# Layer-1 key projection of the context moved ahead of layer 0's routed experts, on the tensor and scalar engines

A Trainium2 kernel in raw Bass, reviewed for correctness before it was run.

## The reference

~~~python
import numpy as np
import jax
import jax.numpy as jnp
def _softmax(x, axis=-1):
    return jax.nn.softmax(x, axis=axis)
def _gelu(x):
    return jax.nn.gelu(x, approximate=True)
def _silu(x):
    return jax.nn.silu(x)
def _sigmoid(x):
    return jax.nn.sigmoid(x)
def _layernorm(x, axis=-1, eps=1e-05):
    m = jnp.mean(x, axis=axis, keepdims=True)
    v = jnp.var(x, axis=axis, keepdims=True)
    return (x - m) / jnp.sqrt(v + eps)
def _scatter_add(tgt, idx, src, axis=0):
    return tgt.at[idx].add(src)
def _segment_sum(src, seg, n):
    return jax.ops.segment_sum(src, seg, n)
kernel_name = 'mk_flamingo_gated_d2_seqx_r8_b286d2'
def setup_inputs(seed: int=0):
    np.random.seed(seed)
    _w = jnp.asarray
    def _rec_inputs():
        import jax
        import jax.numpy as jnp
        _rk = jax.random.key(seed)
        x = -0.0002928 + 1 * jax.random.normal(jax.random.fold_in(_rk, 1), (4, 256, 128), jnp.float32)
        _lenS = 256 - jax.random.randint(jax.random.fold_in(_rk, 7), (4,), 0, max(1, 256 // 4) + 1, jnp.int32)
        _lenS2 = 512 - jax.random.randint(jax.random.fold_in(_rk, 8), (4,), 0, max(1, 512 // 4) + 1, jnp.int32)
        _ctx_512P = jax.random.normal(jax.random.fold_in(_rk, 11), (4, 16, 64), jnp.float32)
        _ctx_512c = jax.random.dirichlet(jax.random.fold_in(_rk, 511), 0.3 * jnp.ones((16,), jnp.float32), (4, 512))
        _ctx_512t = jnp.einsum('bsk,bkd->bsd', _ctx_512c, _ctx_512P)
        _ctx_512t = _ctx_512t * jax.lax.rsqrt(jnp.mean(jnp.square(_ctx_512t)) + 1e-12) * 0.953939
        ctx_512 = 0.00222621 + 0.99962 * (_ctx_512t + 0.3 * jax.random.normal(jax.random.fold_in(_rk, 611), (4, 512, 64), jnp.float32))
        _g = jax.random.normal(jax.random.fold_in(_rk, 9001), (2, 2), jnp.float32)
        _g = jnp.sign(_g) * jnp.maximum(jnp.abs(_g), 1.0) + (_g == 0) * 1.0
        g_xattn = _g[0]
        g_ffn = _g[1]
        return (x, ctx_512, g_xattn, g_ffn)
    x, ctx_512, g_xattn, g_ffn = _rec_inputs()
    def _L0_xattn_setup():
        import jax, jax.numpy as jnp
        import numpy as np
        B, T, TC, C, CC, H = (2, 256, 64, 128, 64, 16)
        D = C // H
        def _heads(t):
            b, l, _ = t.shape
            return t.reshape(b, l, H, D).transpose(0, 2, 1, 3)
        key = jax.random.key(seed)
        ks = jax.random.split(key, 18)
        w = lambda k, i, o: jax.random.normal(k, (i, o), jnp.float32) / np.sqrt(i).astype(np.float32)
        return {'x': jax.random.normal(ks[0], (B, T, C), jnp.float32), 'cross_input': jax.random.normal(ks[1], (B, TC, CC), jnp.float32), 'Wk': w(ks[2], C, C), 'bk': jnp.zeros((C,), jnp.float32), 'Wq': w(ks[3], C, C), 'bq': jnp.zeros((C,), jnp.float32), 'Wv': w(ks[4], C, C), 'bv': jnp.zeros((C,), jnp.float32), 'Wck': w(ks[5], CC, C), 'bck': jnp.zeros((C,), jnp.float32), 'Wcq': w(ks[6], C, C), 'bcq': jnp.zeros((C,), jnp.float32), 'Wcv': w(ks[7], CC, C), 'bcv': jnp.zeros((C,), jnp.float32), 'Wp': w(ks[8], C, C), 'bp': jnp.zeros((C,), jnp.float32)}
    _L0_xattn_all = _L0_xattn_setup()
    _L0_xattn_in = {k: v for k, v in _L0_xattn_all.items() if k in ('Wk', 'bk', 'Wq', 'bq', 'Wv', 'bv', 'Wck', 'bck', 'Wcq', 'bcq', 'Wcv', 'bcv', 'Wp', 'bp')}
    del _L0_xattn_all
    def _L0_ffn_setup():
        import jax, jax.numpy as jnp
        import numpy as np
        TOP_K = 2
        CAPACITY_FACTOR = 1.25
        def _moe_forward(x, gate_w, wi_gate, wi_up, wo):
            B, S, D = x.shape
            E = wi_gate.shape[0]
            N = B * S
            capacity = max(int(N / E * CAPACITY_FACTOR), 1)
            x_flat = x.reshape(N, D)
            router_logits = x_flat @ gate_w.T
            router_probs = jax.nn.softmax(router_logits, axis=-1)
            top_k_probs, top_k_idx = jax.lax.top_k(router_probs, TOP_K)
            top_k_probs = top_k_probs / jnp.sum(top_k_probs, axis=-1, keepdims=True)
            out = jnp.zeros_like(x_flat)
            experts = jnp.arange(E, dtype=jnp.int32)
            for k in range(TOP_K):
                eid = top_k_idx[:, k]
                ew = top_k_probs[:, k]
                onehot = (eid[:, None] == experts[None, :]).astype(jnp.int32)
                pos_all = jnp.cumsum(onehot, axis=0) - 1
                pos = jnp.take_along_axis(pos_all, eid[:, None].astype(jnp.int32), axis=1)[:, 0]
                valid = pos < capacity
                pos_c = jnp.where(valid, pos, 0)
                disp = jnp.zeros((E, capacity, D), x_flat.dtype).at[eid, pos_c].add(jnp.where(valid[:, None], x_flat, 0.0))
                gate = jax.nn.silu(jnp.einsum('ecd,efd->ecf', disp, wi_gate))
                up = jnp.einsum('ecd,efd->ecf', disp, wi_up)
                expert_out = jnp.einsum('ecf,edf->ecd', gate * up, wo)
                tok_out = expert_out[eid, pos_c]
                out = out + jnp.where(valid[:, None], ew[:, None] * tok_out, 0.0)
            return out.reshape(B, S, D)
        key = jax.random.key(seed)
        k1, k2, k3, k4, k5 = jax.random.split(key, 5)
        B, S, D, F, E = (4, 256, 128, 512, 8)
        return {'x': jax.random.normal(k1, (B, S, D), dtype=jnp.float32), 'gate_w': jax.random.normal(k2, (E, D), dtype=jnp.float32) * 0.02, 'wi_gate': jax.random.normal(k3, (E, F, D), dtype=jnp.float32) * 0.02, 'wi_up': jax.random.normal(k4, (E, F, D), dtype=jnp.float32) * 0.02, 'wo': jax.random.normal(k5, (E, D, F), dtype=jnp.float32) * 0.02}
    _L0_ffn_all = _L0_ffn_setup()
    _L0_ffn_in = {k: v for k, v in _L0_ffn_all.items() if k in ('gate_w', 'wi_gate', 'wi_up', 'wo')}
    del _L0_ffn_all
    def _L1_xattn_setup():
        import jax, jax.numpy as jnp
        import numpy as np
        B, LQ, LK = (8, 256, 256)
        QD, KD, VD = (128, 64, 64)
        key = jax.random.key(seed)
        ks = jax.random.split(key, 9)
        s = 0.02
        return {'query': jax.random.normal(ks[0], (B, LQ, QD), jnp.float32), 'key': jax.random.normal(ks[1], (B, LK, KD), jnp.float32), 'value': jax.random.normal(ks[2], (B, LK, VD), jnp.float32), 'Wq': jax.random.normal(ks[3], (QD, QD), jnp.float32) * s, 'bq': jnp.zeros((QD,), jnp.float32), 'Wk': jax.random.normal(ks[4], (KD, QD), jnp.float32) * s, 'bk': jnp.zeros((QD,), jnp.float32), 'Wv': jax.random.normal(ks[5], (VD, QD), jnp.float32) * s, 'bv': jnp.zeros((QD,), jnp.float32)}
    _L1_xattn_all = _L1_xattn_setup()
    _L1_xattn_in = {k: v for k, v in _L1_xattn_all.items() if k in ('Wq', 'bq', 'Wk', 'bk', 'Wv', 'bv')}
    del _L1_xattn_all
    def _L1_ffn_setup():
        import jax, jax.numpy as jnp
        import numpy as np
        E = 8
        K = 2
        DIM = 128
        DFF = 256
        def _moe(x, Wg, bg, w1, w2):
            B, S, D = x.shape
            t = x.reshape(-1, D)
            logits = t @ Wg.T + bg
            probs = jax.nn.softmax(logits, axis=-1)
            topw, topi = jax.lax.top_k(probs, K)
            topw = topw / jnp.sum(topw, axis=-1, keepdims=True)
            combine = jnp.sum(jax.nn.one_hot(topi, E, dtype=t.dtype) * topw[..., None], axis=1)
            def body(acc, packed):
                w1e, w2e, ce = packed
                h = t @ w1e.T
                gate, up = jnp.split(h, 2, axis=-1)
                a = jax.nn.silu(gate) * up
                o = a @ w2e.T
                return (acc + ce[:, None] * o, None)
            out, _ = jax.lax.scan(body, jnp.zeros_like(t), (w1, w2, combine.T))
            return out.reshape(B, S, D)
        key = jax.random.key(seed)
        ks = jax.random.split(key, 5)
        B, S = (4, 256)
        x = jax.random.normal(ks[0], (B, S, DIM), dtype=jnp.float32)
        Wg = jax.random.normal(ks[1], (E, DIM), dtype=jnp.float32) * 0.02
        bg = jax.random.normal(ks[2], (E,), dtype=jnp.float32) * 0.02
        w1 = jax.random.normal(ks[3], (E, DFF, DIM), dtype=jnp.float32) * 0.02
        w2 = jax.random.normal(ks[4], (E, DIM, DFF // 2), dtype=jnp.float32) * 0.02
        return {'x': x, 'Wg': Wg, 'bg': bg, 'w1': w1, 'w2': w2}
    _L1_ffn_all = _L1_ffn_setup()
    _L1_ffn_in = {k: v for k, v in _L1_ffn_all.items() if k in ('Wg', 'bg', 'w1', 'w2')}
    del _L1_ffn_all
    return {'x': x, 'ctx_512': ctx_512, 'g_xattn': g_xattn, 'g_ffn': g_ffn, 'L0_xattn_Wk': _L0_xattn_in['Wk'], 'L0_xattn_bk': _L0_xattn_in['bk'], 'L0_xattn_Wq': _L0_xattn_in['Wq'], 'L0_xattn_bq': _L0_xattn_in['bq'], 'L0_xattn_Wv': _L0_xattn_in['Wv'], 'L0_xattn_bv': _L0_xattn_in['bv'], 'L0_xattn_Wck': _L0_xattn_in['Wck'], 'L0_xattn_bck': _L0_xattn_in['bck'], 'L0_xattn_Wcq': _L0_xattn_in['Wcq'], 'L0_xattn_bcq': _L0_xattn_in['bcq'], 'L0_xattn_Wcv': _L0_xattn_in['Wcv'], 'L0_xattn_bcv': _L0_xattn_in['bcv'], 'L0_xattn_Wp': _L0_xattn_in['Wp'], 'L0_xattn_bp': _L0_xattn_in['bp'], 'L0_ffn_gate_w': _L0_ffn_in['gate_w'], 'L0_ffn_wi_gate': _L0_ffn_in['wi_gate'], 'L0_ffn_wi_up': _L0_ffn_in['wi_up'], 'L0_ffn_wo': _L0_ffn_in['wo'], 'L1_xattn_Wq': _L1_xattn_in['Wq'], 'L1_xattn_bq': _L1_xattn_in['bq'], 'L1_xattn_Wk': _L1_xattn_in['Wk'], 'L1_xattn_bk': _L1_xattn_in['bk'], 'L1_xattn_Wv': _L1_xattn_in['Wv'], 'L1_xattn_bv': _L1_xattn_in['bv'], 'L1_ffn_Wg': _L1_ffn_in['Wg'], 'L1_ffn_bg': _L1_ffn_in['bg'], 'L1_ffn_w1': _L1_ffn_in['w1'], 'L1_ffn_w2': _L1_ffn_in['w2']}
def reference(x, ctx_512, g_xattn, g_ffn, L0_xattn_Wk, L0_xattn_bk, L0_xattn_Wq, L0_xattn_bq, L0_xattn_Wv, L0_xattn_bv, L0_xattn_Wck, L0_xattn_bck, L0_xattn_Wcq, L0_xattn_bcq, L0_xattn_Wcv, L0_xattn_bcv, L0_xattn_Wp, L0_xattn_bp, L0_ffn_gate_w, L0_ffn_wi_gate, L0_ffn_wi_up, L0_ffn_wo, L1_xattn_Wq, L1_xattn_bq, L1_xattn_Wk, L1_xattn_bk, L1_xattn_Wv, L1_xattn_bv, L1_ffn_Wg, L1_ffn_bg, L1_ffn_w1, L1_ffn_w2):
    import jax
    import jax.numpy as jnp
    def _L0_xattn_ref(x, cross_input, Wk, bk, Wq, bq, Wv, bv, Wck, bck, Wcq, bcq, Wcv, bcv, Wp, bp):
        import jax, jax.numpy as jnp
        import numpy as np
        B, T, TC, C, CC, H = (2, 256, 64, 128, 64, 16)
        D = C // H
        def _heads(t):
            b, l, _ = t.shape
            return t.reshape(b, l, H, D).transpose(0, 2, 1, 3)
        scale = np.float32(1.0 / np.sqrt(D))
        q = _heads(x @ Wq + bq)
        k = _heads(x @ Wk + bk)
        v = _heads(x @ Wv + bv)
        att = jnp.einsum('bhqd,bhkd->bhqk', q, k) * scale
        causal = jnp.tril(jnp.ones((T, T), bool))
        att = jnp.where(causal[None, None], att, -jnp.inf)
        y = jnp.einsum('bhqk,bhkd->bhqd', jax.nn.softmax(att, axis=-1), v)
        qc = _heads(x @ Wcq + bcq)
        kc = _heads(cross_input @ Wck + bck)
        vc = _heads(cross_input @ Wcv + bcv)
        attc = jnp.einsum('bhqd,bhkd->bhqk', qc, kc) * scale
        y = y + jnp.einsum('bhqk,bhkd->bhqd', jax.nn.softmax(attc, axis=-1), vc)
        y = y.transpose(0, 2, 1, 3).reshape(x.shape[0], T, C)
        return y @ Wp + bp
    def _L0_ffn_ref(x, gate_w, wi_gate, wi_up, wo):
        import jax, jax.numpy as jnp
        import numpy as np
        TOP_K = 2
        CAPACITY_FACTOR = 1.25
        def _moe_forward(x, gate_w, wi_gate, wi_up, wo):
            B, S, D = x.shape
            E = wi_gate.shape[0]
            N = B * S
            capacity = max(int(N / E * CAPACITY_FACTOR), 1)
            x_flat = x.reshape(N, D)
            router_logits = x_flat @ gate_w.T
            router_probs = jax.nn.softmax(router_logits, axis=-1)
            top_k_probs, top_k_idx = jax.lax.top_k(router_probs, TOP_K)
            top_k_probs = top_k_probs / jnp.sum(top_k_probs, axis=-1, keepdims=True)
            out = jnp.zeros_like(x_flat)
            experts = jnp.arange(E, dtype=jnp.int32)
            for k in range(TOP_K):
                eid = top_k_idx[:, k]
                ew = top_k_probs[:, k]
                onehot = (eid[:, None] == experts[None, :]).astype(jnp.int32)
                pos_all = jnp.cumsum(onehot, axis=0) - 1
                pos = jnp.take_along_axis(pos_all, eid[:, None].astype(jnp.int32), axis=1)[:, 0]
                valid = pos < capacity
                pos_c = jnp.where(valid, pos, 0)
                disp = jnp.zeros((E, capacity, D), x_flat.dtype).at[eid, pos_c].add(jnp.where(valid[:, None], x_flat, 0.0))
                gate = jax.nn.silu(jnp.einsum('ecd,efd->ecf', disp, wi_gate))
                up = jnp.einsum('ecd,efd->ecf', disp, wi_up)
                expert_out = jnp.einsum('ecf,edf->ecd', gate * up, wo)
                tok_out = expert_out[eid, pos_c]
                out = out + jnp.where(valid[:, None], ew[:, None] * tok_out, 0.0)
            return out.reshape(B, S, D)
        return _moe_forward(x, gate_w, wi_gate, wi_up, wo)
    def _L1_xattn_ref(query, key, value, Wq, bq, Wk, bk, Wv, bv):
        import jax, jax.numpy as jnp
        import numpy as np
        B, LQ, LK = (8, 256, 256)
        QD, KD, VD = (128, 64, 64)
        q = jnp.einsum('bld,de->ble', query, Wq) + bq
        k = jnp.einsum('bld,de->ble', key, Wk) + bk
        v = jnp.einsum('bld,de->ble', value, Wv) + bv
        scores = jnp.einsum('bqe,bke->bqk', q, k)
        attn = jax.nn.softmax(scores, axis=-1)
        out = jnp.einsum('bqk,bke->bqe', attn, v)
        return out
    def _L1_ffn_ref(x, Wg, bg, w1, w2):
        import jax, jax.numpy as jnp
        import numpy as np
        E = 8
        K = 2
        DIM = 128
        DFF = 256
        def _moe(x, Wg, bg, w1, w2):
            B, S, D = x.shape
            t = x.reshape(-1, D)
            logits = t @ Wg.T + bg
            probs = jax.nn.softmax(logits, axis=-1)
            topw, topi = jax.lax.top_k(probs, K)
            topw = topw / jnp.sum(topw, axis=-1, keepdims=True)
            combine = jnp.sum(jax.nn.one_hot(topi, E, dtype=t.dtype) * topw[..., None], axis=1)
            def body(acc, packed):
                w1e, w2e, ce = packed
                h = t @ w1e.T
                gate, up = jnp.split(h, 2, axis=-1)
                a = jax.nn.silu(gate) * up
                o = a @ w2e.T
                return (acc + ce[:, None] * o, None)
            out, _ = jax.lax.scan(body, jnp.zeros_like(t), (w1, w2, combine.T))
            return out.reshape(B, S, D)
        return _moe(x, Wg, bg, w1, w2)
    x = x + jnp.tanh(g_xattn[0]) * _L0_xattn_ref(_layernorm(x, axis=-1), ctx_512, L0_xattn_Wk, L0_xattn_bk, L0_xattn_Wq, L0_xattn_bq, L0_xattn_Wv, L0_xattn_bv, L0_xattn_Wck, L0_xattn_bck, L0_xattn_Wcq, L0_xattn_bcq, L0_xattn_Wcv, L0_xattn_bcv, L0_xattn_Wp, L0_xattn_bp)
    x = x + jnp.tanh(g_ffn[0]) * _L0_ffn_ref(_layernorm(x, axis=-1), L0_ffn_gate_w, L0_ffn_wi_gate, L0_ffn_wi_up, L0_ffn_wo)
    x = x + jnp.tanh(g_xattn[1]) * _L1_xattn_ref(_layernorm(x, axis=-1), ctx_512, ctx_512, L1_xattn_Wq, L1_xattn_bq, L1_xattn_Wk, L1_xattn_bk, L1_xattn_Wv, L1_xattn_bv)
    x = x + jnp.tanh(g_ffn[1]) * _L1_ffn_ref(_layernorm(x, axis=-1), L1_ffn_Wg, L1_ffn_bg, L1_ffn_w1, L1_ffn_w2)
    return x
_drawn_inputs = setup_inputs
def setup_inputs(seed=0):
    import zlib
    import numpy as np
    out = dict(_drawn_inputs(seed))
    spreads = {'g_ffn': (-1.0, 0.6),
     'L0_xattn_bk': (0.0, 0.8),
     'L0_xattn_bq': (0.0, 0.561),
     'L0_xattn_bv': (0.0, 0.1),
     'L0_xattn_bck': (0.0, 0.8),
     'L0_xattn_bcq': (0.0, 0.506),
     'L0_xattn_bcv': (0.0, 0.1),
     'L0_xattn_bp': (0.0, 0.1),
     'L1_xattn_bq': (0.0, 0.8),
     'L1_xattn_bk': (0.0, 0.8),
     'L1_xattn_bv': (0.0, 0.1)}
    factors = {'L0_ffn_gate_w': 8.0,
     'L0_ffn_wi_gate': 8.0,
     'L0_ffn_wi_up': 8.0,
     'L0_ffn_wo': 8.0,
     'L1_xattn_Wq': 4.823,
     'L1_xattn_Wk': 4.96,
     'L1_ffn_Wg': 8.0,
     'L1_ffn_bg': 8.0,
     'L1_ffn_w1': 8.0,
     'L1_ffn_w2': 8.0}
    for name, (base, spread) in spreads.items():
        noise = np.random.default_rng([zlib.crc32(name.encode()), seed]).standard_normal(out[name].shape)
        drawn = base * np.exp(spread * noise) if base else spread * noise
        out[name] = jnp.asarray(drawn.astype(out[name].dtype))
    for name, factor in factors.items():
        out[name] = (out[name] * factor).astype(out[name].dtype)
    return out
~~~

## The kernel before

This version passed the check below.

Parts that the change does not touch are left out, as marked.

~~~python
from contextlib import ExitStack
import concourse.bass as bass
from concourse import mybir
F32 = mybir.dt.float32
BF16 = mybir.dt.bfloat16
U32 = mybir.dt.uint32
ALU = mybir.AluOpType
ACT = mybir.ActivationFunctionType
AX = mybir.AxisListType
P = 128
BANK = 512
EPS = 1e-5
CAPACITY_FACTOR = 1.25
NEG = -1.0e30
Q_PART = (0, 0, 0, 1, 1, 2)
K_PART = (0, 1, 2, 0, 1, 0)
B_Q, B_CQ, B_K = range(3)
def flamingo_gated_kernel(nc, a, out):
    B, S, D = a["x"].shape
    SC, DC = a["ctx_512"].shape[1:]
    H = 16
    HD = D // H
    SCALE = float(HD) ** -0.5
    NT = B * S // P
    QT = S // P
    NC = B * SC // P
    CT = SC // P
    TOK = B * S
    E = a["L0_ffn_gate_w"].shape[0]
    NF0 = a["L0_ffn_wi_gate"].shape[1] // P
    NF1 = a["L1_ffn_w1"].shape[1] // 2 // P
    CAPACITY = max(int(TOK / E * CAPACITY_FACTOR), 1)
    assert D == P and QT == 2 and CT == 4 and NF1 == 1 and NF0 == 4 and E == 8 and HD == 8
    PAIR, PAR = H // 2, 2
    NPROD = len(Q_PART)
    GROUP = 64 // HD
    M_ROW = NPROD
    QW = 2 * S
    KW = S + SC
    XW = QW + KW
    HA = HD + 1
    QUAD = 4
    ZW = 4 * (D + 1)
    NPT = 2 * 3 * QUAD
    P_BATCHES = 3
    S2_BANK, S2_RING = 4, 3
    ctx = ExitStack()
    with ctx:
        def sb(name, shape, dt=F32):
            return ctx.enter_context(nc.sbuf_tensor(name, shape, dt))
        def sem(name):
            return ctx.enter_context(nc.semaphore(name))
# ... lines 53 to 99 left out
        N_P_PARTS = P_BATCHES * 3 * XW // (2 * BANK)
        N_P_MORE = NPT - 2 * (2 * XW // BANK) - N_P_PARTS
# ... lines 102 to 133 left out
        EW = 3 * NF0 * P
        N_SPARE = 2
        assert KW * PAIR // 2 == 2 * EW
        SLOTS = 2 * CAPACITY
        NST = 3
        ST_ROWS = (P, P, SLOTS - 2 * P)
        assert 0 < ST_ROWS[2] <= P and SLOTS % 64 == 0
        ZROWS = E * SLOTS
        rows_in = nc.dram_tensor("rows_in", [ZROWS, D + 1], F32, kind="Internal").ap()
        rows_back = nc.dram_tensor("rows_back", [2 * TOK, D], F32, kind="Internal").ap()
# ... lines 144 to 165 left out
        AFTER_HH = 2 * NF0 * SLOTS
# ... lines 167 to 180 left out
        psum = ctx.enter_context(nc.psum_tensor("psum", [P, 8 * BANK], F32))
# ... lines 182 to 254 left out
        kv1_full = sem("kv1_full")
        kv1_act = sem("kv1_act")
        q1_full = sem("q1_full")
        q1_act = sem("q1_act")
# ... lines 259 to 279 left out
        N_FIRST = len(jobs) - 5
        for b in range(B):
            jobs += [("v", b), ("cv", b)]
        JOB_RING = (4, 5, 6)
        job_bank = [j % 8 if j < N_FIRST else JOB_RING[(j - N_FIRST) % len(JOB_RING)] for j in range(len(jobs))]
        N_TO_MIX = len(jobs) - N_FIRST
# ... lines 286 to 291 left out
        NPART = 2 * B
        PP = PAIR // 2
# ... lines 294 to 298 left out
        TURN_LAG = 2
# ... lines 300 to 310 left out
        LEAD = N1 + 7
        def pass1_before(step):
            return min(len(pass1), LEAD + -(-step * (N1 + 1) // (3 * PP)))
        NHEAD = B * H
# ... lines 315 to 318 left out
        NHT = TOK // BANK
        TPH = BANK // P
        EARLY = 3 * QT
        EARLY_AT = dict(rows=81, project=83, turn=89, router=91, count=94)
# ... lines 323 to 329 left out
        O_BANK = 7
        TAKE_AT = 0
        N_ZERO = 2
        FAR = 1.0e6
        N_CONSTS = 13
        DOWN_AFTER = 1
        KV1_BANK = [2, 3, 4, 5] * 2
        N_IN_LATE = 11
        N_IN_WCK, N_IN_WQ, N_IN_W = 2, 6, 6
        UNITS1 = [(s, e) for s in range(NHT) for e in range(E)]
        CHOOSE_AFTER, WEIGH_AFTER = 2, 3
        HALF_AFTER = 1
        DN_BANK = [6, 7, 1, 0]
        W_BANK = [4, 5]
        WEIGH_AT = 12
        def taken_after(i):
            return 0 if i < WEIGH_AFTER else min(i, 2 * (i - WEIGH_AFTER) + 1)
        LG_BANK = [(1, 3), (0,)]
        COUNT_BANK = [0, 7]
        GW_AT = 2 * P
        RSTD_AFTER, RSTD_PUT = 3 * H + 2 * QUAD - 1, 8
# ... lines 351 to 358 left out
        SPLIT_DVE = 2
# ... lines 360 to 363 left out
        NG = NHEAD // QUAD
        STEPS = 3 * QUAD // 2
        TURN_AT = 1
        ROUNDS_AT = ((), (0, 1), (2,), (3,), (4,), (5,))
        TAIL = NG - 5
        assert pass1_before(STEPS * (TAIL + 2)) == len(pass1)
        TURN_BANK = 3
        O_BANKS = (O_BANK, 2)
# ... lines 372 to 600 left out
        def _(act):
# ... lines 602 to 606 left out
            act.dma_start(w_ck[0:DC, :], a["L0_xattn_Wck"]).then_inc(in_wck, 16)
            act.dma_start(w_ck[DC:DC + 1, :], a["L0_xattn_bck"].unsqueeze(0)).then_inc(in_wck, 16)
            for c, name in ((B_Q, "bq"), (B_CQ, "bcq"), (B_K, "bk")):
                act.dma_start(b_rows[c:c + 1, :], a["L0_xattn_" + name].unsqueeze(0)).then_inc(in_wq, 16)
            act.wait_ge(consts, 2)
            act.activation(table[:, :], half_neg[:, 0:1], ACT.Exp)
            def split_middle(b):
                act.wait_ge(rest_in, b + 1)
                act.activation(parts[:, b, 1, :], qk_r[:, b % 2, :], ACT.Copy).then_inc(mid_in, 1)
            for j, (kind, i) in enumerate(jobs):
                if j == job_at("k", 0) + 1:
                    load(w_v[:, :], a["L0_xattn_Wv"])
                    load(b_v[DC:DC + 1, :], a["L0_xattn_bv"].unsqueeze(0))
                    load(w_cv[0:DC, :], a["L0_xattn_Wcv"])
                    load(w_cv[DC:DC + 1, :], a["L0_xattn_bcv"].unsqueeze(0))
                    load(gates[:, 0:2], a["g_xattn"].partition_broadcast(P))
                    load(gates[:, 2:4], a["g_ffn"].partition_broadcast(P))
                    assert count[0] == N_IN_W, count[0]
                if (kind, i) == ("q", 3):
                    split_middle(2)
                if (kind, i) == ("v", 1):
                    split_middle(3)
                act.wait_ge(job_done, j + 1)
                if kind in ("q", "k", "ck") and i >= 2:
                    act.wait_ge(rest_in, i - 1)
                src, dst = bank(job_bank[j]), qk[:, i % 2, :]
                if kind == "ct":
                    act.activation(c_t[0:DC, i * BANK:(i + 1) * BANK], src[0:DC, :], ACT.Copy).then_inc(job_act, 1)
                elif kind == "xt":
                    act.activation(h_t[:, i * S:(i + 1) * S], src[:, 0:S], ACT.Copy).then_inc(job_act, 1)
                elif kind == "bias":
                    act.activation(b_col[:, :], src[:, 0:3], ACT.Copy).then_inc(job_act, 1)
                elif kind == "q":
                    act.wait_ge(job_act, taken_count(job_at("bias", 0)))
                    act.activation(dst[:, 0:S], src[:, 0:S], ACT.Identity, bias=b_col[:, B_Q:B_Q + 1])
                    act.activation(dst[:, S:QW], src[:, S:QW], ACT.Identity,
                                   bias=b_col[:, B_CQ:B_CQ + 1]).then_inc(job_act, 1)
                elif kind == "k":
                    act.activation(dst[:, QW:QW + S], src[:, 0:S], ACT.Identity,
                                   bias=b_col[:, B_K:B_K + 1]).then_inc(job_act, 1)
                elif kind == "v":
                    act.activation(v_aug[:, QT * i:QT * (i + 1), :, 0:HD],
                                   src[:, 0:QT * D].rearrange("p (t h d) -> p t h d", t=QT, h=H),
                                   ACT.Copy).then_inc(job_act, 1)
                elif kind == "cv":
                    act.activation(v_aug[:, NT + CT * i:NT + CT * (i + 1), :, 0:HD],
                                   src.rearrange("p (t h d) -> p t h d", t=CT, h=H), ACT.Copy).then_inc(job_act, 1)
                else:
                    act.activation(dst[:, QW + S:XW], src[:, :], ACT.Copy).then_inc(job_act, 1)
                    if i >= SPLIT_DVE:
                        act.wait_ge(job_act, taken_count(j))
                        act.activation(parts[:, i, 0, :], dst, ACT.Copy).then_inc(high_act, 1)
            act.wait_ge(in_w, 16 * N_IN_W)
            act.activation(tanh_g[:, :], gates[:, :], ACT.Tanh).then_inc(tanh_in, 1)
            def take_values(n):
                act.wait_ge(pv_done, n + 1)
                if n >= 1:
                    act.wait_ge(o_full, n)
                act.activation(ot_sb[:, :], bank(O_BANK), ACT.Copy).then_inc(ot_in, 1)
            act.wait_ge(parts_in, B)
            parts_under = {}
            for i in range(N_P_PARTS):
                for n in range(i * 2 * BANK // (3 * XW), ((i + 1) * 2 * BANK - 1) // (3 * XW) + 1):
                    if n not in parts_under.values():
                        parts_under[NPT - N_P_PARTS + i] = n
            def take_sums(n):
                act.wait_ge(o_full, n + 1)
                if n >= 2:
                    act.wait_ge(y_in, n - 1)
                act.activation(o_sb[:, n % 2], s2_bank(ot_place[n]).rearrange("p (k h c) -> p k h c", k=2 * QT, h=QUAD)
                               [:, :, :, 0:HA], ACT.Copy).then_inc(p_in, 1)
            for u in range(3 * NHEAD):
                head, w = 2 * (u // 6) + u % 2, (S + P if u % 6 < 2 else BANK)
                if u in parts_under:
                    wait_laid(act, parts_under[u])
                act.wait_ge(s2_full, u + 1)
                if u >= NPT and u % (3 * QUAD) == 0:
                    act.wait_ge(pv_done, u // (3 * QUAD) - 1)
                act.activation(p_slots[u % NPT][:, 0:w], s2_bank(s2_place[u])[:, 0:w], ACT.Exp,
                               scale=SCALE).then_inc(p_in, 1)
                n, k = u // (3 * QUAD), u % (3 * QUAD)
                if k == TAKE_AT and 2 <= n < TAIL + 2:
                    take_values(n - 2)
                if k == 2 * TURN_AT + 1 and 2 <= n < TAIL + 2:
                    take_sums(n - 2)
            def take_ht(i):
                act.wait_ge(ht_full[i], 1)
                act.activation(h_t[:, 0:BANK], bank(0), ACT.Copy).then_inc(ht_act[i], 1)
            def weigh(layer):
                act.wait_ge(gap_in[layer], 2 - layer)
                act.activation(e_gap[:, :], gap[:, :], ACT.Exp).then_inc(e_gap_in[layer], 1)
            def take_weights(e, j):
                k = 3 * e + j
                act.wait_ge(tr_full[0], k + 1)
                if j == 0 and e >= 2:
                    act.wait_ge(tr_full[0], 3 * (e - 1))
                act.activation(w_t[e][:, j, :], bank(W_BANK[k % 2]), ACT.Copy).then_inc(wt_in[0], 1)
            def routed_experts():
                def take_down(e):
                    act.wait_ge(dn_full[0], e + 1)
                    if e >= 2:
                        act.wait_ge(eo_out[e % 2], 48 * (e // 2))
                    act.activation(eo[:, e % 2, 0:2], bank(6)[:, 0:2 * D].rearrange("p (t d) -> p t d", t=2), ACT.Copy)
                    act.activation(eo[0:ST_ROWS[2], e % 2, 2], bank(6)[0:ST_ROWS[2], 2 * D:3 * D],
                                   ACT.Copy).then_inc(dn_taken[0], 1)
                for e in range(E):
                    for f in range(NF0):
                        i = NF0 * e + f
                        act.wait_ge(gu_full[0], i + 1)
                        if i >= 2:
                            act.wait_ge(hh_in[0], i - 1)
                        act.activation(sg[:, i % 2, 0:SLOTS], bank(2 + 2 * (i % 2))[:, 0:SLOTS],
                                       ACT.Silu).then_inc(sg_in[0], 1)
                        if f == DOWN_AFTER + 1 and e > 0:
                            take_down(e - 1)
                take_down(E - 1)
            def dense_experts():
                take_ht(3)
                act.activation(table[:, :], half_neg[:, 0:1], ACT.Silu)
                for i in range(len(UNITS1)):
                    act.wait_ge(gu_full[1], i + 1)
                    if i >= 2:
                        act.wait_ge(hh_in[1], i - 1)
                    act.activation(sg[:, i % 2, :], bank(2 + 2 * (i % 2)), ACT.Silu).then_inc(sg_in[1], 1)
                    if i == WEIGH_AFTER:
                        weigh(1)
            for n in range(3 * E):
                if n == WEIGH_AT:
                    weigh(0)
                take_weights(n // 3, n % 3)
            routed_experts()
            for j in range(2 * B):
                act.wait_ge(kv1_full, j + 1)
                src = bank(KV1_BANK[j])
                if j < B:
                    act.activation(k1_t[:, j * BANK:(j + 1) * BANK], src, ACT.Copy).then_inc(kv1_act, 1)
                else:
                    dst = v1[:, CT * (j - B):CT * (j - B + 1), :]
                    act.activation(dst, src.rearrange("p (t d) -> p t d", t=CT), ACT.Copy).then_inc(kv1_act, 1)
            act.activation(table[:, :], half_neg[:, 0:1], ACT.Exp)
            for e in range(E):
                act.wait_ge(tr_full[1], e + 1)
                act.activation(w1_t[:, e], bank(e % 2)[:, 0:3 * P].rearrange("p (m f) -> p m f", m=3),
                               ACT.Copy).then_inc(wt_in[1], 1)
            take_ht(2)
            for s in range(NHT):
                act.wait_ge(q1_full, s + 1)
                act.activation(q1_t[:, s, :], bank(4 + s), ACT.Identity,
                               bias=b1_col[:, :]).then_inc(q1_act, 1)
            for t in range(NT):
                act.wait_ge(nm1_in, t + 1)
                if t >= 2:
                    act.wait_ge(p1t_full, t - 1)
                act.activation(p1[:, t % 2, :], bank(t % 2), ACT.Exp, bias=s1_nmax[:, t:t + 1],
                               accum_out=s1_sum[:, t:t + 1]).then_inc(p1_in, 1)
            dense_experts()
        @block.vector
        def _(dve):
            link = linker(dve, dve_step)
            def permute(dst, src):
                dve.tensor_copy(dst.rearrange("k (par d pair) -> k par d pair", pair=PAIR, par=PAR),
                                src[:, :].rearrange("k (pair par d) -> k par d pair", pair=PAIR, par=PAR))\
                   .then_inc(perm_in, 1)
            def halves(s):
                return range(s * TPH, (s + 1) * TPH)
            def statistics(i, s, x):
                tiles = range(*groups_of(i)[s])
                for t in tiles:
                    ins = dve.bn_stats(ln_stats[:, t, :], x[:, t, :])
                link(ins)
                for t in tiles:
                    dve.bn_aggr(ln_mv[:, t, :], ln_stats[:, t, :]).then_inc(stats_in[i], 1)
            def normalise(i, s, x):
                dve.wait_ge(rstd_in[i], s + 1)
                for t in range(*groups_of(i)[s]):
                    dve.tensor_scalar(h_sb[:, t, :], x[:, t, :], ln_mv[:, t, 0:1], ln_rstd[:, t:t + 1],
                                      ALU.subtract, ALU.mult).then_inc(h_in[i], 1)
            dve.memset(zeros[:, :], 0.0).then_inc(zero_in, 1)
            dve.wait_ge(in_x[0], 16)
            statistics(0, 0, x_sb)
            dve.wait_ge(in_wck, 16 * N_IN_WCK)
            permute(w_perm[0:DC + 1, 3, :], w_ck)
            normalise(0, 0, x_sb)
            dve.wait_ge(in_wq, 16 * N_IN_WQ)
            for dst, src in ((b_perm[:, :], b_rows), (w_perm[:, 0, :], w_q), (w_perm[:, 1, :], w_cq), (w_perm[:, 2, :], w_k)):
                permute(dst, src)
            dve.wait_ge(in_x[1], 16)
            statistics(0, 1, x_sb)
            def split(b, first, end, last):
                cols = slice(first, end)
                link(dve.tensor_copy(parts[:, b, 0, cols], qk[:, b, cols]))
                ins = dve.tensor_tensor(qk_r[:, b, cols], qk[:, b, cols], parts[:, b, 0, cols], ALU.subtract)
                if last:
                    ins.then_inc(rest_in, 1)
                    dve.wait_ge(rest_in, b + 1)
                else:
                    link(ins)
                link(dve.tensor_copy(parts[:, b, 1, cols], qk_r[:, b, cols]))
                ins = dve.tensor_tensor(parts[:, b, 2, cols], qk_r[:, b, cols], parts[:, b, 1, cols], ALU.subtract)
                ins.then_inc(parts_in if last else early_in, 1)
            dve.wait_ge(job_act, taken_count(job_at("ck", 0)))
            split(0, QW + S, XW, False)
            statistics(0, 2, x_sb)
            normalise(0, 1, x_sb)
            dve.wait_ge(job_act, taken_count(job_at("q", 0)))
            split(0, 0, QW, False)
            normalise(0, 2, x_sb)
            dve.wait_ge(job_act, taken_count(job_at("k", 0)))
            split(0, QW, QW + S, True)
            for b in range(1, SPLIT_DVE):
                dve.wait_ge(job_act, taken_count(job_at("ck", b)))
                split(b, 0, XW, True)
            def split_max(n):
                dve.wait_ge(s1_free, split_after[n] + 1)
                whole = nmax[:, n % 2].rearrange("p t r q k -> p (t r) (q k)")
                part = [nmax_p[:, n % 2, :, i, :] for i in range(3)]
                link(dve.tensor_copy(part[0], whole))
                link(dve.tensor_tensor(nmax_r[:, :, :], whole, part[0], ALU.subtract))
                link(dve.tensor_copy(part[1], nmax_r[:, :, :]))
                dve.tensor_tensor(part[2], nmax_r[:, :, :], part[1], ALU.subtract).then_inc(split_in, 1)
            def divide(n):
                dve.wait_ge(p_in, ot_place[n] + 1)
                dve.reciprocal(o_rec[:, n % 2].rearrange("p k h -> p (k h)"),
                               o_sb[:, n % 2].rearrange("p k h d -> p (k h) d")[:, :, HD]).then_inc(rec_in, 1)
            sums_after = {}
            for n in range(TAIL):
                at = pass1_before(STEPS * (n + 2) + TURN_AT) + 1
                assert at < len(pass1)
                sums_after.setdefault(at, []).append(n)
            for i, u in enumerate(pass1):
                dve.wait_ge(s1_full, i + 1)
                src = bank(2 * (i % 2), 2)
                if u[0] == "turn":
                    if u[1] >= 2:
                        dve.wait_ge(mrow_in[u[1] - 2], 16 * PAR)
                    dve.tensor_copy(nmax_t[:, u[1] % 2, :],
                                    src[0:2 * PAR * 3 * PP, 0:S // 2].bitcast(BF16)).then_inc(s1_free, 1)
                else:
                    kind, b, t, g = u
                    n = {"cross": 1, "late": 2, "early": 4}[kind]
                    g %= PP // n
                    dst = nmax[:, b % 2, t, :, :, int(kind == "cross")]
                    dve.tensor_reduce(dst[:, :, n * g:n * (g + 1)],
                                      src.rearrange("p (r q k) -> p r q k", r=PAR, q=n),
                                      AX.X, ALU.max, negate=True).then_inc(s1_free, 1)
                    if i == split_after[b]:
                        split_max(b)
                if i == 1:
                    wait_taken(dve, max(j for j in range(len(jobs)) if job_bank[j] == O_BANK))
                    dve.memset(bank(O_BANK), 0.0).then_inc(o_clear, 1)
                for n in sums_after.get(i, ()):
                    divide(n)
            def take_values(n):
                dve.wait_ge(pv_done, n + 1)
                dve.wait_ge(o_full, n)
                dve.tensor_copy(ot_sb[:, :], bank(o_bank(n))).then_inc(ot_in, 1)
            def divide_last(n):
                dve.wait_ge(o_full, n + 1)
                dve.wait_ge(y_in, min(n - 1, TAIL))
                turned = bank(TURN_BANK).rearrange("p (k h c) -> p k h c", k=2 * QT, h=QUAD)
                link(dve.reciprocal(o_rec[:, n % 2], turned[:, :, :, HD]))
                link(dve.tensor_tensor(o_n[:, n % 2], turned[:, :, :, 0:HD],
                                       o_rec[:, n % 2].unsqueeze(3).to_broadcast([P, 2 * QT, QUAD, HD]), ALU.mult))
                b, at = n // (H // QUAD), n % (H // QUAD) * QUAD * HD
                dve.tensor_tensor(y_sb[:, QT * b:QT * (b + 1), at:at + QUAD * HD],
                                  o_n[:, n % 2, 0:QT].rearrange("p t h d -> p t (h d)"),
                                  o_n[:, n % 2, QT:2 * QT].rearrange("p t h d -> p t (h d)"),
                                  ALU.add).then_inc(y_tail, 1)
            def take_rows_turned(dst, full, taken, pieces):
                for number, place, at, first, end in pieces:
# ... lines 877 to 941 left out
            def ways_back():
                for e in range(E):
                    dve.wait_ge(xs_in[e], 16 * 2)
                for rows, tiles in ((slice(0, P), slice(0, 2)), (slice(0, ST_ROWS[2]), slice(2, NST))):
# ... lines 946 to 951 left out
                    dve.tensor_copy(back_at[rows, :, tiles], f).then_inc(back_in, 1)
            def routed_experts():
                def take_rows(e):
                    dve.wait_ge(xt_full, e + 1)
# ... lines 956 to 1055 left out
            weigh_routed()
            routed_experts()
            for s in range(NHT):
                normalise(2, s, x_sb)
# ... lines 1060 to 1087 left out
        def _(pe):
# ... lines 1089 to 1243 left out
            ROUNDS = 2 + CT
# ... lines 1245 to 1309 left out
                elif step == EARLY_AT["count"]:
                    count_rows(0, 0, EARLY)
            for step in range(STEPS * NG):
                n, k = step // STEPS, step % STEPS
                while done < pass1_before(step):
                    pass1_unit(done)
                    done += 1
                scores2(step)
                if n >= 1:
                    for r in ROUNDS_AT[k]:
                        values(n - 1, r)
                if n >= 2 and k == TURN_AT:
                    turn_values(n - 2)
                route_early(step)
            for r in range(ROUNDS):
                values(NG - 1, r, range(0, 2))
            turn_values(NG - 2)
            for r in range(ROUNDS):
                values(NG - 1, r, range(2, QUAD))
            turn_values(NG - 1)
            pe.wait_ge(p_in, len(s2_place) + len(ot_place))
            def transpose_weights(e, j):
                k = 3 * e + j
                if j == 0:
                    pe.wait_ge(raw_in[e], 48)
                if k >= 2:
                    pe.wait_ge(wt_in[0], k - 1)
                for f in range(NF0):
                    ins = pe.transpose(bank(W_BANK[k % 2])[:, f * P:(f + 1) * P], raw[e][:, j, f, :], ident[:, :])
                ins.then_inc(tr_full[0], 1)
            turned = [0]
            def turn_weights(n):
                for i in range(n):
                    transpose_weights(turned[0] // 3, turned[0] % 3)
                    turned[0] += 1
            turn_rows(y_sb, y_ready, yt_full, 0, EARLY, NT)
            turn_weights(1)
            project_rows(3, 1, 0, EARLY, NT)
            turn_weights(5)
            def transpose_half(i, s):
                for t in range(TPH):
                    pe.wait_ge(h_in[i], s * TPH + t + 1)
                    ins = pe.transpose(bank(s)[:, t * P:(t + 1) * P], h_sb[:, s * TPH + t, :], ident[:, :])
                ins.then_inc(ht_full[i], 1)
            def transpose_h(i):
                for s in range(NHT):
                    transpose_half(i, s)
            def router():
                for t in range(NT):
                    pe.wait_ge((ht_act if t < TPH else ht_dve)[3], 1)
                    ins = pe.matmul(bank(LG_BANK[1][0])[:, t * E:(t + 1) * E], h_t[:, t * P:(t + 1) * P], gw_t[:, 1, :],
                                    start=True, stop=True)
                ins.then_inc(lg_full[1], 1)
            def routed_experts():
                def transpose_rows(e):
                    pe.wait_ge(xs_in[e], 16 * 2)
                    if e > 0:
                        pe.wait_ge(xt_in, e)
                    for t in range(NST):
                        m = ST_ROWS[t]
                        ins = pe.transpose(bank(7)[:, t * P:t * P + m], xs[0:m, e, t, 0:D], ident[0:m, 0:m])
                    ins.then_inc(xt_full, 1)
                def go_down(e):
                    pe.wait_ge(wt_in[0], 3 * (e + 1))
                    pe.wait_ge(hh_in[0], NF0 * (e + 1))
                    if e > 0:
                        pe.wait_ge(dn_taken[0], e)
                    for t in range(NST):
                        m = ST_ROWS[t]
                        for f in range(NF0):
                            ins = pe.matmul(bank(6)[0:m, t * D:(t + 1) * D], hh[:, e % 2, f, t * P:t * P + m],
                                            w_t[e][:, 2, f * P:(f + 1) * P], start=(f == 0), stop=(f == NF0 - 1))
                    ins.then_inc(dn_full[0], 1)
                transpose_rows(0)
                for e in range(E):
                    for f in range(NF0):
                        i = NF0 * e + f
                        if f == 0:
                            pe.wait_ge(wt_in[0], 3 * e + 2)
                            pe.wait_ge(xt_in, e + 1)
                        if i == 1:
                            pe.wait_ge(wt_in[0], 3 * E)
                        if i >= 2:
                            pe.wait_ge(hh_in[0], i - 1)
                        for m in range(2):
                            ins = pe.matmul(bank(2 + 2 * (i % 2) + m)[:, 0:SLOTS], w_t[e][:, m, f * P:(f + 1) * P],
                                            xs_t[:, e % 2, :], start=True, stop=True)
                        ins.then_inc(gu_full[0], 1)
                        if f == DOWN_AFTER and e > 0:
                            go_down(e - 1)
                        if f == 2 and e + 1 < E:
                            transpose_rows(e + 1)
                go_down(E - 1)
            def dense_experts():
                transpose_half(3, 0)
                def go_down(n):
                    s, e = UNITS1[n]
                    pe.wait_ge(hh_in[1], n + 1)
                    if n >= 4:
                        pe.wait_ge(dn_taken[1], n - 3)
                    for t in range(TPH):
                        ins = pe.matmul(bank(DN_BANK[n % 4])[:, t * P:(t + 1) * P], hh1[:, n % 2, t * P:(t + 1) * P],
                                        w1_t[:, e, 2, :], start=True, stop=True)
                    ins.then_inc(dn_full[1], 1)
                for i, (s, e) in enumerate(UNITS1):
                    if e == 0:
                        pe.wait_ge([ht_act, ht_dve][s][3], 1)
                    if i == 1:
                        pe.wait_ge(x3_in, NT)
                    if i >= 2:
                        pe.wait_ge(hh_in[1], i - 1)
                    for m in range(2):
                        ins = pe.matmul(bank(2 + 2 * (i % 2) + m), w1_t[:, e, m, :],
                                        h_t[:, s * BANK:(s + 1) * BANK], start=True, stop=True)
                    ins.then_inc(gu_full[1], 1)
                    if i == HALF_AFTER:
                        transpose_half(3, 1)
                        router()
                    elif i == HALF_AFTER + 1:
                        for n in range(i):
                            go_down(n)
                    elif i > HALF_AFTER + 1:
                        go_down(i - 1)
                go_down(len(UNITS1) - 1)
            turn_rows(h_sb, h_ready, ht_full[1], 0, EARLY, NT)
            turn_weights(1)
            route_rows(3, LG_BANK[0][1], EARLY, NT)
            turn_weights(3)
            count_rows(1, EARLY, NT)
            turn_weights(3 * E - turned[0])
            routed_experts()
            def context(j):
                if j >= 4:
                    pe.wait_ge(kv1_act, j - 3)
                dst = bank(KV1_BANK[j])
                if j < B:
                    ins = pe.matmul(dst, w1_k[:, :], c_t[:, j * SC:(j + 1) * SC], start=True, stop=True)
                else:
                    for c in range(CT):
                        tok = (CT * (j - B) + c) * P
                        ins = pe.matmul(dst[:, c * P:(c + 1) * P], c_t[:, tok:tok + P], w1_v[:, :],
                                        start=True, stop=True)
                ins.then_inc(kv1_full, 1)
            for j in range(2 * B):
                context(j)
            pe.wait_ge(raw1_in, 16 * 3)
            pe.wait_ge(wt_in[0], 3 * E)
            for e in range(E):
                if e >= 2:
                    pe.wait_ge(wt_in[1], e - 1)
                for m in range(3):
                    ins = pe.transpose(bank(e % 2)[:, m * P:(m + 1) * P], raw1[:, e, m, :], ident[:, :])
                ins.then_inc(tr_full[1], 1)
            pe.wait_ge(wt_in[1], E)
            transpose_h(2)
            pe.wait_ge(kv1_act, 2 * B)
            for s in range(NHT):
                pe.wait_ge([ht_act, ht_dve][s][2], 1)
                pe.matmul(bank(4 + s), w1_q[:, :], h_t[:, s * BANK:(s + 1) * BANK],
                          start=True, stop=True).then_inc(q1_full, 1)
            def scores1(t):
                pe.wait_ge(q1_act, t // TPH + 1)
                if t >= 2:
                    pe.wait_ge(p1_in, t - 1)
                b = t // QT
                pe.matmul(bank(t % 2), q1_t[:, t // TPH, t % TPH * P:(t % TPH + 1) * P], k1_t[:, b * SC:(b + 1) * SC],
                          start=True, stop=True).then_inc(sc1_full, 1)
            def values1(t):
                pe.wait_ge(p1t_in, t + 1)
                if t < NHT:
                    pe.wait_ge(q1_act, t + 1)
                if t >= 2:
                    pe.wait_ge(x3_in, t - 1)
                for c in range(CT):
                    ins = pe.matmul(bank(4 + t % 2)[:, 0:D], p1_t[:, t % 2, c * P:(c + 1) * P], v1[:, CT * (t // QT) + c, :],
                                    start=(c == 0), stop=(c == CT - 1))
                ins.then_inc(o1_full, 1)
            scores1(0)
            for t in range(NT):
                if t + 1 < NT:
                    scores1(t + 1)
                pe.wait_ge(p1_in, t + 1)
                if t >= 2:
                    pe.wait_ge(p1t_in, t - 1)
                for c in range(CT):
                    ins = pe.transpose(bank(2 + t % 2)[:, c * P:(c + 1) * P], p1[:, t % 2, c * P:(c + 1) * P], ident[:, :])
                ins.then_inc(p1t_full, 1)
                if t >= 1:
                    values1(t - 1)
            values1(NT - 1)
            dense_experts()
_INS = ['x', 'ctx_512', 'g_xattn', 'g_ffn', 'L0_xattn_Wk', 'L0_xattn_bk', 'L0_xattn_Wq', 'L0_xattn_bq', 'L0_xattn_Wv',
        'L0_xattn_bv', 'L0_xattn_Wck', 'L0_xattn_bck', 'L0_xattn_Wcq', 'L0_xattn_bcq', 'L0_xattn_Wcv', 'L0_xattn_bcv',
        'L0_xattn_Wp', 'L0_xattn_bp', 'L0_ffn_gate_w', 'L0_ffn_wi_gate', 'L0_ffn_wi_up', 'L0_ffn_wo', 'L1_xattn_Wq',
        'L1_xattn_bq', 'L1_xattn_Wk', 'L1_xattn_bk', 'L1_xattn_Wv', 'L1_xattn_bv', 'L1_ffn_Wg', 'L1_ffn_bg',
        'L1_ffn_w1', 'L1_ffn_w2']
def kernel(**inputs):
    import numpy as _np
    import concourse.bacc as _bacc
    from concourse import mybir as _mybir
    from concourse.bass_utils import run_bass_kernel_spmd as _run
    nc = _bacc.Bacc("TRN2", target_bir_lowering=False, num_devices=1)
    arrays, aps = {}, {}
    for name in _INS:
        arr = _np.ascontiguousarray(inputs[name])
        arrays[f"in_{name}_dram"] = arr
        aps[name] = nc.dram_tensor(f"in_{name}_dram", arr.shape, _mybir.dt.from_np(arr.dtype),
                                   kind="ExternalInput").ap()
    out = nc.dram_tensor("out_0_dram", inputs["x"].shape, _mybir.dt.float32, kind="ExternalOutput").ap()
    flamingo_gated_kernel(nc, aps, out)
    r = _run(nc, [arrays], core_ids=[0])
    return r.results[0]["out_0_dram"]
~~~

## The change

The key projection of the context for layer 1's cross attention depends only on `c_t` and `w1_k`, so it need not wait for layer 0's routed experts. The change issues its four matmuls right after the last expert-weight transposes and copies the results to `k1_t` before the expert loop, filling time in which the tensor engine would otherwise wait for gathered rows. The four value projections stay after the experts. A wait on `kv1_act` keeps the expert matmuls off banks 2 to 5 until the keys have been copied out.

~~~diff
--- before.py
+++ after.py
@@ -733,17 +733,21 @@
             for n in range(3 * E):
                 if n == WEIGH_AT:
                     weigh(0)
                 take_weights(n // 3, n % 3)
-            routed_experts()
-            for j in range(2 * B):
+            def take_context(j):
                 act.wait_ge(kv1_full, j + 1)
                 src = bank(KV1_BANK[j])
                 if j < B:
                     act.activation(k1_t[:, j * BANK:(j + 1) * BANK], src, ACT.Copy).then_inc(kv1_act, 1)
                 else:
                     dst = v1[:, CT * (j - B):CT * (j - B + 1), :]
                     act.activation(dst, src.rearrange("p (t d) -> p t d", t=CT), ACT.Copy).then_inc(kv1_act, 1)
+            for j in range(B):
+                take_context(j)
+            routed_experts()
+            for j in range(B, 2 * B):
+                take_context(j)
             act.activation(table[:, :], half_neg[:, 0:1], ACT.Exp)
             for e in range(E):
                 act.wait_ge(tr_full[1], e + 1)
                 act.activation(w1_t[:, e], bank(e % 2)[:, 0:3 * P].rearrange("p (m f) -> p m f", m=3),
@@ -1436,9 +1440,8 @@
             route_rows(3, LG_BANK[0][1], EARLY, NT)
             turn_weights(3)
             count_rows(1, EARLY, NT)
             turn_weights(3 * E - turned[0])
-            routed_experts()
             def context(j):
                 if j >= 4:
                     pe.wait_ge(kv1_act, j - 3)
                 dst = bank(KV1_BANK[j])
@@ -1449,9 +1452,13 @@
                         tok = (CT * (j - B) + c) * P
                         ins = pe.matmul(dst[:, c * P:(c + 1) * P], c_t[:, tok:tok + P], w1_v[:, :],
                                         start=True, stop=True)
                 ins.then_inc(kv1_full, 1)
-            for j in range(2 * B):
+            for j in range(B):
+                context(j)
+            pe.wait_ge(kv1_act, B)
+            routed_experts()
+            for j in range(B, 2 * B):
                 context(j)
             pe.wait_ge(raw1_in, 16 * 3)
             pe.wait_ge(wt_in[0], 3 * E)
             for e in range(E):
~~~

## The check

The check is the build for the chip, then a run in the instruction-level simulator with its race detector on. The run must end, and the outputs must be finite and agree with the reference within bounds. The ways it can end:

A. it passes
B. a data race: two accesses to the same memory (SBUF, PSUM or DRAM) that nothing orders, a PSUM bank conflict among them
C. a semaphore race: a wait that different increments can meet, or an increment or clear that is not ordered with a wait and can change what the wait sees
D. deadlock or hang: instructions wait on each other for ever, whether the build finds the cycle, the simulator stops, or the run times out
E. NaN or inf turns up in an output or on the way
F. wrong values: finite, but they differ from the reference by more than the check allows
G. a read of memory that was never written or still holds another tile's data, or an access out of bounds
H. the build refuses the kernel: no space, an operand or instruction that the hardware rules do not allow, or a check of the builder such as low-precision accumulation
I. the chip stops the program with an error

## The review, before the run

**PSUM banks 4 and 5 on entry to the early projection (least trust).** `W_BANK = [4, 5]` holds the expert-weight transposes and `KV1_BANK = [2, 3, 4, 5] * 2` holds the context products.

There are 3*E = 24 transpose groups. Before the last call 1+5+1+3 = 10 are issued, so `turn_weights(3 * E - turned[0])` issues k = 10..23. Group 22 lands in bank 4 and group 23 in bank 5.

The only guard in `transpose_weights` is `pe.wait_ge(wt_in[0], k - 1)`. At k = 23 the tensor engine has therefore waited for 22 copies, which are groups 0..21. Nothing has yet waited for ScalarE's `take_weights` of group 22 (wt_in = 23) or group 23 (wt_in = 24).

The next instructions are now `context(0)` to `context(3)`. Their only guard is `if j >= 4: pe.wait_ge(kv1_act, j - 3)`, so these four wait for nothing. `context(2)` writes bank 4 while `act.activation(w_t[e][:, j, :], bank(W_BANK[k % 2]), ACT.Copy)` for group 22 may still be reading it. `context(3)` does the same to bank 5 and group 23.

Two 512-column matmuls in banks 2 and 3 come first, but delay is not ordering. ScalarE cannot even start group 23 until `tr_full[0]` reaches 24, on completion of the tensor-engine instruction just before `context(0)`.

In the old order `routed_experts()` came first. It contains `if i == 1: pe.wait_ge(wt_in[0], 3 * E)`, placed just before the first expert write to banks 4 and 5. It therefore also covered the later `context(2)` and `context(3)`. The move puts these writes ahead of that wait.

The new `pe.wait_ge(kv1_act, B)` comes after all four matmuls, so it cannot protect their writes. The Trainium skill's PSUM page says that a tensor-engine write and a ScalarE read of the same bank and quadrant at once is a collision that the hardware does not arbitrate. A detector that follows semaphores has no edge from the copy to the write.

**Banks 2 and 3 on entry.** Bank 2 last held attention values. Their copies lead through `ot_in` to the turns, and the tensor engine then waits on `p_in`. Bank 3 held the late logits from `route_rows(3, LG_BANK[0][1], EARLY, NT)`. `count_rows(1, EARLY, NT)` follows and presumably waits for VectorE's routing of them. That body is not shown, but it looks ordered.

**Keys against experts.** `pe.wait_ge(kv1_act, B)` needs 4 and ScalarE produces 4 in `for j in range(B)`. Expert writes to banks 2 to 5 then follow the key copies. Safe.

**Values after experts.** The final `go_down` waits for `hh_in[0]` = 32, so all Silu reads and products from banks 2 to 5 are finished. `context(4..7)` wait for kv1_act 1..4, already met. Safe.

**Counts and deadlock.** `kv1_full` and `kv1_act` still total 8, in the same j order on both engines. The tensor engine runs transposes, keys, experts, values. ScalarE runs weight copies, key copies, experts, value copies. `weigh(0)` at n = 12 depends on routing work issued earlier. There is no cycle.

**Operands.** Rows `0:DC` of `c_t` were written by the early `ct` jobs. The wait that covers `w1_k` is not in the shown code and must now hold earlier. `k1_t` is written before the experts, so any storage it shares with a buffer live during routing would be a second hazard; the allocation is not shown. Both are weaker suspicions than the bank reuse.

**Shapes, dtypes, numerics.** The matmuls, copies and slices are unchanged. Copy was already used at this point on ScalarE.

Chances: A 6%, B 86%, C 1%, D 1%, E 1%, F 2%, G 2%, H 0.5%, I 0.5%.

Forecast: B.

## The result

The version failed with a data race.

~~~text
PsumBankConflict: PSUM bank conflict (core 0): PE WRITE(psum) and the earlier Activation READ(psum) both use PSUM bank 4, partitions 0-31, and nothing orders them: the earlier instruction is Activation instruction #288 and engine PE is only synchronized with Activation instructions through #287. Two engines may not access one 2048-byte PSUM bank within the same 32-partition quadrant at the same time, reads included and whether or not their bytes overlap (here partitions 0-127 on Activation and 0-127 on PE): the bank is one single-ported RAM per partition and the hardware does not arbitrate. On trn2 the NEFF runs to completion and NRT reports TRAINIUM_NC_ERROR_TYPE_PSUM_COLLISION (NRT_EXEC_COMPLETED_WITH_ERR, code 1004), a colliding read can return corrupted data and a colliding Activation or DVE write is mostly dropped; measured for every pairing of a PE write, an Activation read or write and a DVE read or write in one block, clean across quadrants and across banks. Order the two with a semaphore wait, or put them on different banks. (neuron-cc's scheduler fences such pairs, in a pass concourse does not run; Tile serializes the accesses to each PSUM bank.)
Prior Instruction I-1255 : ACT Activation wait:S[tr_full0]>=23 out=[dt.float32@kcat_set+8192:[[12288, 128], [1, 512]]] in=[dt.float32@psum_set+2048:[[4096, 128], [1, 512]], 0, 1, 0] func=ActivationFunctionType.Copy  update:S[wt_in0]++1
Current Instruction I-4391 :  PE Matmult out=[dt.float32@psum_set+2048:[[4096, 128], [1, 512]]] in=[dt.float32@c_t_set+1024:[[2048, 65], [1, 512]], dt.float32@w1_k_set:[[128, 65], [1, 128]]] start_tensor_calc=True stop_tensor_calc=True tile_size=(128, 128) tile_position=(0, 0)  update:S[kv1_full]++1
~~~

## The repair

A later version passed the same check. Against the failing version:

~~~diff
--- before.py
+++ after.py
@@ -1448,18 +1448,20 @@
                 if j < B:
                     ins = pe.matmul(dst, w1_k[:, :], c_t[:, j * SC:(j + 1) * SC], start=True, stop=True)
                 else:
                     for c in range(CT):
                         tok = (CT * (j - B) + c) * P
                         ins = pe.matmul(dst[:, c * P:(c + 1) * P], c_t[:, tok:tok + P], w1_v[:, :],
                                         start=True, stop=True)
                 ins.then_inc(kv1_full, 1)
             for j in range(B):
+                if KV1_BANK[j] in W_BANK:
+                    pe.wait_ge(wt_in[0], 3 * E)
                 context(j)
             pe.wait_ge(kv1_act, B)
             routed_experts()
             for j in range(B, 2 * B):
                 context(j)
             pe.wait_ge(raw1_in, 16 * 3)
             pe.wait_ge(wt_in[0], 3 * E)
             for e in range(E):
                 if e >= 2:
~~~

## Why

The move put writes to PSUM banks 4 and 5 ahead of the wait that used to guard those banks.

`take_weights` copies the transposed expert weights out of `bank(W_BANK[k % 2])`, with `W_BANK = [4, 5]`. There are 3*E = 24 groups, k = 0 to 23. Group 22 (e = 7, j = 1) uses bank 4 and group 23 (e = 7, j = 2) uses bank 5.

On the tensor engine, the only wait in `transpose_weights` that guards a bank is the one for its own reuse: `pe.wait_ge(wt_in[0], k - 1)`. At k = 23 that is a wait for 22, which proves that the copies of groups 0 to 21 have finished. It says nothing about the copies of groups 22 and 23.

The new code then runs `for j in range(B): context(j)`. `KV1_BANK = [2, 3, 4, 5] * 2` sends j = 2 to bank 4 and j = 3 to bank 5. The only wait in `context` is under `if j >= 4:`, so trips 0 to 3 wait for nothing. The new `pe.wait_ge(kv1_act, B)` stands after all four.

The message fits this trip by trip:

- The Activation instruction waits for `S[tr_full0]>=23`, so k + 1 = 23 and k = 22.
- It reads `psum_set+2048`, which is 4 * 512, the start of bank 4.
- The matmul reads `c_t_set+1024`, which is j * SC with SC = 512, so j = 2. It writes the same bank 4.
- "Only synchronized with Activation instructions through #287", while the read is #288, agrees with a last wait that covered group 21 and stopped one copy short.

In the old order `routed_experts()` came before every `context` call. Its `if i == 1: pe.wait_ge(wt_in[0], 3 * E)` was there for the experts' first write to banks 4 and 5, and it covered the context writes as well. Once the calls moved in front of it, they lost that cover.

The repair adds two lines before `context(j)`: `if KV1_BANK[j] in W_BANK:` and `pe.wait_ge(wt_in[0], 3 * E)`. They act at j = 2 and j = 3. A value of 24 is reached only when ScalarE has finished all 24 copies, so the edge from copy to write now exists. This is a real cure: it orders the two accesses and does not hide them.

The wait at j = 2 does all the work. The one at j = 3 is already met, and a single wait at j = 2 should serve as well (not run). Trips 0 and 1 still run without the wait. They write banks 2 and 3, which the weight copies do not read, and the check passed with them so.

The wait adds no cycle. The transposes of groups 22 and 23 are issued before it, and ScalarE takes them before it turns to `take_context`.

The ScalarE half of the change, which splits the copies into `range(B)` and `range(B, 2 * B)`, has no part in the fault; the repair leaves it alone. `pe.wait_ge(kv1_act, B)` guards the next hand-over, from key copies to expert matmuls, and also stays.

The message names only the first conflict. The same gap exists for bank 5 (group 23 against `context(3)`), but no run shows it reported. Nor does any run show whether the values in `w_t` would have come out wrong.

## On a chip

It could do harm: the Trainium skill's PSUM page says that a tensor-engine write and a ScalarE read of one bank and quadrant at the same time raise a collision error (status 1004), and that the colliding read mostly returns wrong data, here the last expert's weights. Whether the two overlap on a given run depends on how long the group 23 transposes and the matmuls of `context(0)` and `context(1)` take against ScalarE's copy of group 22, which nothing shown measures.

## The review in hindsight

The review was right, and it named the very pair in the message: `context(2)` against the copy of group 22 in bank 4.

The deciding step was to put a number on the last wait before the moved code: "At k = 23 the tensor engine has therefore waited for 22 copies, which are groups 0..21." It then found where the missing cover used to be, in `if i == 1: pe.wait_ge(wt_in[0], 3 * E)`, and saw that the move jumps over it. It also refused to count the two matmuls in banks 2 and 3 as an ordering.

It tested the wait that looks like the guard, `pe.wait_ge(kv1_act, B)`, and rejected it because it follows the writes.

Its two weaker suspicions, the load of `w1_k` and storage shared with `k1_t`, were left open and marked as resting on code not shown. The repaired version leaves both as they were and passes.

## What to carry to other kernels

When a block of instructions moves ahead of another, list the waits inside the block it jumps over; some of them may have been protecting the moved code as well. For each PSUM bank the moved code writes, find the last access on each other engine and check that a wait the writer has already passed covers it, directly or through later work of that engine; where the writer waits on that access's own semaphore, count whether the latest such wait reaches its increment. A wait of the form k - 1 in a loop over two banks leaves the last two copies uncovered when the loop ends, so before the waiting engine writes those banks again, check for a wait that reaches the last copy out of each; the full count covers both copies.
